# Handing PSUM-to-SBUF copies over one bank at a time in the two attention stages, and moving the value copy earlier on the scalar engine

A Trainium2 kernel in raw Bass, reviewed for correctness before it was run.

## The reference

~~~python
import numpy as np
import jax
import jax.numpy as jnp
def _softmax(x, axis=-1):
    return jax.nn.softmax(x, axis=axis)
def _gelu(x):
    return jax.nn.gelu(x, approximate=True)
def _silu(x):
    return jax.nn.silu(x)
def _sigmoid(x):
    return jax.nn.sigmoid(x)
def _layernorm(x, axis=-1, eps=1e-05):
    m = jnp.mean(x, axis=axis, keepdims=True)
    v = jnp.var(x, axis=axis, keepdims=True)
    return (x - m) / jnp.sqrt(v + eps)
def _scatter_add(tgt, idx, src, axis=0):
    return tgt.at[idx].add(src)
def _segment_sum(src, seg, n):
    return jax.ops.segment_sum(src, seg, n)
kernel_name = 'mk_flamingo_gated_d2_seqx_r8_4e25d2'
def setup_inputs(seed: int=0):
    np.random.seed(seed)
    _w = jnp.asarray
    def _rec_inputs():
        import jax
        import jax.numpy as jnp
        _rk = jax.random.key(seed)
        x = -0.0002928 + 1 * jax.random.normal(jax.random.fold_in(_rk, 1), (64, 64, 128), jnp.float32)
        _lenS = 64 - jax.random.randint(jax.random.fold_in(_rk, 7), (64,), 0, max(1, 64 // 4) + 1, jnp.int32)
        _lenS2 = 64 - jax.random.randint(jax.random.fold_in(_rk, 8), (64,), 0, max(1, 64 // 4) + 1, jnp.int32)
        _ctx_1024P = jax.random.normal(jax.random.fold_in(_rk, 11), (64, 16, 128), jnp.float32)
        _ctx_1024c = jax.random.dirichlet(jax.random.fold_in(_rk, 511), 0.3 * jnp.ones((16,), jnp.float32), (64, 64))
        _ctx_1024t = jnp.einsum('bsk,bkd->bsd', _ctx_1024c, _ctx_1024P)
        _ctx_1024t = _ctx_1024t * jax.lax.rsqrt(jnp.mean(jnp.square(_ctx_1024t)) + 1e-12) * 0.953939
        ctx_1024 = -1.39393e-06 + 0.999914 * (_ctx_1024t + 0.3 * jax.random.normal(jax.random.fold_in(_rk, 611), (64, 64, 128), jnp.float32))
        _validS = jnp.arange(64)[None, :] < _lenS[:, None]
        _validS2 = jnp.arange(64)[None, :] < _lenS2[:, None]
        _causal = jnp.tril(jnp.ones((64, 64), dtype=bool))
        mask_BxSxS2_ff0 = jnp.where(jnp.ones((64, 64, 64), dtype=bool), 0.0, -1000000000.0).astype(jnp.float32)
        _g = jax.random.normal(jax.random.fold_in(_rk, 9001), (2, 2), jnp.float32)
        _g = jnp.sign(_g) * jnp.maximum(jnp.abs(_g), 1.0) + (_g == 0) * 1.0
        g_xattn = _g[0]
        g_ffn = _g[1]
        return (x, ctx_1024, mask_BxSxS2_ff0, g_xattn, g_ffn)
    x, ctx_1024, mask_BxSxS2_ff0, g_xattn, g_ffn = _rec_inputs()
    def _L0_xattn_setup():
        import jax, jax.numpy as jnp
        import numpy as np
        import math
        D = 128
        H = 16
        HD = D // H
        def _split_heads(x, B, L):
            return x.reshape(B, L, H, HD).transpose(0, 2, 1, 3)
        key = jax.random.key(seed)
        ks = jax.random.split(key, 12)
        B, L = (2, 256)
        s = 1.0 / math.sqrt(D)
        inp = {'q': jax.random.normal(ks[0], (B, L, D), jnp.float32), 'k': jax.random.normal(ks[1], (B, L, D), jnp.float32), 'v': jax.random.normal(ks[2], (B, L, D), jnp.float32), 'Wq': jax.random.normal(ks[3], (D, D), jnp.float32) * s, 'bq': jnp.zeros((D,), jnp.float32), 'Wk': jax.random.normal(ks[4], (D, D), jnp.float32) * s, 'bk': jnp.zeros((D,), jnp.float32), 'Wv': jax.random.normal(ks[5], (D, D), jnp.float32) * s, 'bv': jnp.zeros((D,), jnp.float32), 'Wo': jax.random.normal(ks[6], (D, D), jnp.float32) * s, 'bo': jnp.zeros((D,), jnp.float32), 'P': jax.random.normal(ks[7], (H, H), jnp.float32)}
        return inp
    _L0_xattn_all = _L0_xattn_setup()
    _L0_xattn_in = {k: v for k, v in _L0_xattn_all.items() if k in ('Wq', 'bq', 'Wk', 'bk', 'Wv', 'bv', 'Wo', 'bo', 'P')}
    del _L0_xattn_all
    def _L0_ffn_setup():
        import jax, jax.numpy as jnp
        import numpy as np
        B, S, D, F_DIM, E, TOPK = (2, 128, 128, 512, 8, 2)
        key = jax.random.key(seed)
        k0, k1, k2, k3 = jax.random.split(key, 4)
        hidden_states = jax.random.normal(k0, (B, S, D), dtype=jnp.float32)
        router_w = jax.random.normal(k1, (E, D), dtype=jnp.float32) * 0.02
        w1 = jax.random.normal(k2, (E, F_DIM, D), dtype=jnp.float32) * 0.02
        w2 = jax.random.normal(k3, (E, D, F_DIM), dtype=jnp.float32) * 0.02
        expert_scale = jnp.ones((E,), dtype=jnp.float32)
        return {'hidden_states': hidden_states, 'router_w': router_w, 'w1': w1, 'w2': w2, 'expert_scale': expert_scale}
    _L0_ffn_all = _L0_ffn_setup()
    _L0_ffn_in = {k: v for k, v in _L0_ffn_all.items() if k in ('router_w', 'w1', 'w2', 'expert_scale')}
    del _L0_ffn_all
    def _L1_xattn_setup():
        import jax, jax.numpy as jnp
        import numpy as np
        DIM = 128
        CTX_DIM = 128
        HEADS = 16
        DIM_HEAD = 64
        INNER = HEADS * DIM_HEAD
        FF_INNER = 4 * DIM
        EPS = 1e-05
        def layer_norm(x, g, b):
            mu = jnp.mean(x, axis=-1, keepdims=True)
            var = jnp.var(x, axis=-1, keepdims=True)
            return (x - mu) * jax.lax.rsqrt(var + EPS) * g + b
        key = jax.random.key(seed)
        ks = jax.random.split(key, 10)
        b, n, j = (2, 256, 256)
        x = jax.random.normal(ks[0], (b, n, DIM), dtype=jnp.float32)
        context = jax.random.normal(ks[1], (b, j, CTX_DIM), dtype=jnp.float32)
        mask = jnp.zeros((b, n, j), dtype=jnp.float32)
        s = 0.02
        Wq = jax.random.normal(ks[2], (DIM, INNER), dtype=jnp.float32) * s
        Wkv = jax.random.normal(ks[3], (CTX_DIM, 2 * DIM_HEAD), dtype=jnp.float32) * s
        Wout = jax.random.normal(ks[4], (INNER, DIM), dtype=jnp.float32) * s
        W1 = jax.random.normal(ks[5], (DIM, 2 * FF_INNER), dtype=jnp.float32) * s
        W2 = jax.random.normal(ks[6], (FF_INNER, DIM), dtype=jnp.float32) * s
        ln_g = jnp.ones((DIM,), jnp.float32)
        ln_b = jnp.zeros((DIM,), jnp.float32)
        cln_g = jnp.ones((CTX_DIM,), jnp.float32)
        cln_b = jnp.zeros((CTX_DIM,), jnp.float32)
        return {'x': x, 'context': context, 'mask': mask, 'ln_g': ln_g, 'ln_b': ln_b, 'cln_g': cln_g, 'cln_b': cln_b, 'Wq': Wq, 'Wkv': Wkv, 'Wout': Wout, 'W1': W1, 'W2': W2}
    _L1_xattn_all = _L1_xattn_setup()
    _L1_xattn_in = {k: v for k, v in _L1_xattn_all.items() if k in ('ln_g', 'ln_b', 'cln_g', 'cln_b', 'Wq', 'Wkv', 'Wout', 'W1', 'W2')}
    del _L1_xattn_all
    def _L1_ffn_setup():
        import jax, jax.numpy as jnp
        import numpy as np
        D_MODEL = 128
        D_FF = 352
        N_EXPERTS = 8
        key = jax.random.key(seed)
        k_in, k1, k2, k3 = jax.random.split(key, 4)
        scale = 0.02
        inputs = jax.random.normal(k_in, (4, N_EXPERTS * 256, D_MODEL), dtype=jnp.float32)
        w1 = jax.random.normal(k1, (N_EXPERTS, D_MODEL, D_FF), dtype=jnp.float32) * scale
        w3 = jax.random.normal(k3, (N_EXPERTS, D_MODEL, D_FF), dtype=jnp.float32) * scale
        w2 = jax.random.normal(k2, (N_EXPERTS, D_FF, D_MODEL), dtype=jnp.float32) * scale
        return {'inputs': inputs, 'w1': w1, 'w3': w3, 'w2': w2}
    _L1_ffn_all = _L1_ffn_setup()
    _L1_ffn_in = {k: v for k, v in _L1_ffn_all.items() if k in ('w1', 'w3', 'w2')}
    del _L1_ffn_all
    return {'x': x, 'ctx_1024': ctx_1024, 'mask_BxSxS2_ff0': mask_BxSxS2_ff0, 'g_xattn': g_xattn, 'g_ffn': g_ffn, 'L0_xattn_Wq': _L0_xattn_in['Wq'], 'L0_xattn_bq': _L0_xattn_in['bq'], 'L0_xattn_Wk': _L0_xattn_in['Wk'], 'L0_xattn_bk': _L0_xattn_in['bk'], 'L0_xattn_Wv': _L0_xattn_in['Wv'], 'L0_xattn_bv': _L0_xattn_in['bv'], 'L0_xattn_Wo': _L0_xattn_in['Wo'], 'L0_xattn_bo': _L0_xattn_in['bo'], 'L0_xattn_P': _L0_xattn_in['P'], 'L0_ffn_router_w': _L0_ffn_in['router_w'], 'L0_ffn_w1': _L0_ffn_in['w1'], 'L0_ffn_w2': _L0_ffn_in['w2'], 'L0_ffn_expert_scale': _L0_ffn_in['expert_scale'], 'L1_xattn_ln_g': _L1_xattn_in['ln_g'], 'L1_xattn_ln_b': _L1_xattn_in['ln_b'], 'L1_xattn_cln_g': _L1_xattn_in['cln_g'], 'L1_xattn_cln_b': _L1_xattn_in['cln_b'], 'L1_xattn_Wq': _L1_xattn_in['Wq'], 'L1_xattn_Wkv': _L1_xattn_in['Wkv'], 'L1_xattn_Wout': _L1_xattn_in['Wout'], 'L1_xattn_W1': _L1_xattn_in['W1'], 'L1_xattn_W2': _L1_xattn_in['W2'], 'L1_ffn_w1': _L1_ffn_in['w1'], 'L1_ffn_w3': _L1_ffn_in['w3'], 'L1_ffn_w2': _L1_ffn_in['w2']}
def reference(x, ctx_1024, mask_BxSxS2_ff0, g_xattn, g_ffn, L0_xattn_Wq, L0_xattn_bq, L0_xattn_Wk, L0_xattn_bk, L0_xattn_Wv, L0_xattn_bv, L0_xattn_Wo, L0_xattn_bo, L0_xattn_P, L0_ffn_router_w, L0_ffn_w1, L0_ffn_w2, L0_ffn_expert_scale, L1_xattn_ln_g, L1_xattn_ln_b, L1_xattn_cln_g, L1_xattn_cln_b, L1_xattn_Wq, L1_xattn_Wkv, L1_xattn_Wout, L1_xattn_W1, L1_xattn_W2, L1_ffn_w1, L1_ffn_w3, L1_ffn_w2):
    import jax
    import jax.numpy as jnp
    def _L0_xattn_ref(q, k, v, Wq, bq, Wk, bk, Wv, bv, Wo, bo, P):
        import jax, jax.numpy as jnp
        import numpy as np
        import math
        D = 128
        H = 16
        HD = D // H
        def _split_heads(x, B, L):
            return x.reshape(B, L, H, HD).transpose(0, 2, 1, 3)
        B, L, _ = q.shape
        qh = _split_heads(q @ Wq.T + bq, B, L)
        kh = _split_heads(k @ Wk.T + bk, B, L)
        vh = _split_heads(v @ Wv.T + bv, B, L)
        logits = jnp.einsum('bhld,bhmd->bhlm', qh, kh) / math.sqrt(HD)
        logits = jnp.einsum('bhlm,hg->bglm', logits, P)
        attn = jax.nn.softmax(logits, axis=-1)
        out = jnp.einsum('bhlm,bhmd->bhld', attn, vh)
        out = out.transpose(0, 2, 1, 3).reshape(B, L, D)
        return out @ Wo.T + bo
    def _L0_ffn_ref(hidden_states, router_w, w1, w2, expert_scale):
        import jax, jax.numpy as jnp
        import numpy as np
        B, S, D, F_DIM, E, TOPK = (2, 128, 128, 512, 8, 2)
        b, s, d = hidden_states.shape
        xf = hidden_states.reshape(-1, d)
        logits = xf @ router_w.T
        probs = jax.nn.softmax(logits, axis=-1)
        top_w, top_idx = jax.lax.top_k(probs, TOPK)
        top_w = jax.nn.softmax(top_w, axis=-1)
        combine = jnp.sum(jax.nn.one_hot(top_idx, E, dtype=xf.dtype) * top_w[..., None], axis=1)
        h = jax.nn.silu(jnp.einsum('td,efd->tef', xf, w1))
        y = jnp.einsum('tef,edf->ted', h, w2)
        y = y * expert_scale[None, :, None]
        out = jnp.einsum('te,ted->td', combine, y)
        return out.reshape(b, s, d)
    def _L1_xattn_ref(x, context, mask, ln_g, ln_b, cln_g, cln_b, Wq, Wkv, Wout, W1, W2):
        import jax, jax.numpy as jnp
        import numpy as np
        DIM = 128
        CTX_DIM = 128
        HEADS = 16
        DIM_HEAD = 64
        INNER = HEADS * DIM_HEAD
        FF_INNER = 4 * DIM
        EPS = 1e-05
        def layer_norm(x, g, b):
            mu = jnp.mean(x, axis=-1, keepdims=True)
            var = jnp.var(x, axis=-1, keepdims=True)
            return (x - mu) * jax.lax.rsqrt(var + EPS) * g + b
        scale = DIM_HEAD ** (-0.5)
        xn = layer_norm(x, ln_g, ln_b)
        cn = layer_norm(context, cln_g, cln_b)
        b, n, _ = xn.shape
        q = (xn @ Wq).reshape(b, n, HEADS, DIM_HEAD).transpose(0, 2, 1, 3) * scale
        kv = cn @ Wkv
        k, v = jnp.split(kv, 2, axis=-1)
        sim = jnp.einsum('bhid,bjd->bhij', q, k) + mask[:, None, :, :]
        attn = jax.nn.softmax(sim, axis=-1)
        out = jnp.einsum('bhij,bjd->bhid', attn, v)
        out = out.transpose(0, 2, 1, 3).reshape(b, n, INNER) @ Wout
        h = xn @ W1
        val, gate = jnp.split(h, 2, axis=-1)
        out = out + jax.nn.silu(gate) * val @ W2
        return out
    def _L1_ffn_ref(inputs, w1, w3, w2):
        import jax, jax.numpy as jnp
        import numpy as np
        D_MODEL = 128
        D_FF = 352
        N_EXPERTS = 8
        B, T, D = inputs.shape
        E = w1.shape[0]
        C = T // E
        x = inputs.reshape(B, E, C, D)
        gate = jnp.einsum('becd,edf->becf', x, w1)
        up = jnp.einsum('becd,edf->becf', x, w3)
        h = jax.nn.silu(gate) * up
        out = jnp.einsum('becf,efd->becd', h, w2)
        return out.reshape(B, T, D)
    x = x + jnp.tanh(g_xattn[0]) * _L0_xattn_ref(_layernorm(x, axis=-1), ctx_1024, ctx_1024, L0_xattn_Wq, L0_xattn_bq, L0_xattn_Wk, L0_xattn_bk, L0_xattn_Wv, L0_xattn_bv, L0_xattn_Wo, L0_xattn_bo, L0_xattn_P)
    x = x + jnp.tanh(g_ffn[0]) * _L0_ffn_ref(_layernorm(x, axis=-1), L0_ffn_router_w, L0_ffn_w1, L0_ffn_w2, L0_ffn_expert_scale)
    x = x + jnp.tanh(g_xattn[1]) * _L1_xattn_ref(_layernorm(x, axis=-1), ctx_1024, mask_BxSxS2_ff0, L1_xattn_ln_g, L1_xattn_ln_b, L1_xattn_cln_g, L1_xattn_cln_b, L1_xattn_Wq, L1_xattn_Wkv, L1_xattn_Wout, L1_xattn_W1, L1_xattn_W2)
    x = x + jnp.tanh(g_ffn[1]) * _L1_ffn_ref(_layernorm(x, axis=-1), L1_ffn_w1, L1_ffn_w3, L1_ffn_w2)
    return x
_drawn_inputs = setup_inputs
def setup_inputs(seed=0):
    import zlib
    import numpy as np
    out = dict(_drawn_inputs(seed))
    spreads = {'g_ffn': (-1.0, 0.6),
     'L0_xattn_bq': (0.0, 0.1),
     'L0_xattn_bk': (0.0, 2.0),
     'L0_xattn_bv': (0.0, 0.1),
     'L0_xattn_bo': (0.0, 0.1),
     'L0_ffn_expert_scale': (1.0, 0.6),
     'L1_xattn_ln_g': (1.0, 0.6),
     'L1_xattn_ln_b': (0.0, 0.8),
     'L1_xattn_cln_g': (1.0, 0.6),
     'L1_xattn_cln_b': (0.0, 2.0)}
    factors = {'L0_ffn_router_w': 2.906,
     'L1_xattn_Wq': 64.0,
     'L1_xattn_W1': 6.134,
     'L1_xattn_W2': 6.153,
     'L1_ffn_w1': 8.0,
     'L1_ffn_w3': 8.0,
     'L1_ffn_w2': 8.0,
     'L1_xattn_Wkv': 2.992,
     'L1_xattn_Wout': 2.839}
    for name, (base, spread) in spreads.items():
        noise = np.random.default_rng([zlib.crc32(name.encode()), seed]).standard_normal(out[name].shape)
        drawn = base * np.exp(spread * noise) if base else spread * noise
        out[name] = jnp.asarray(drawn.astype(out[name].dtype))
    for name, factor in factors.items():
        out[name] = (out[name] * factor).astype(out[name].dtype)
    return out
~~~

## The kernel before

This version passed the check below.

Parts that the change does not touch are left out, as marked.

~~~python
from contextlib import ExitStack
import concourse.bass as bass
from concourse import mybir
F32 = mybir.dt.float32
ALU = mybir.AluOpType
ACT = mybir.ActivationFunctionType
AX = mybir.AxisListType
D = 128
SEQ = 64
NSEQ = 64
TOK = 128
T = NSEQ * SEQ // TOK
H = 16
HP = H // 2
HD0 = D // H
HD1 = 64
E0 = 8
F0 = 512
FC0 = F0 // 128
REG = NSEQ * SEQ + 128
NS = (2 * NSEQ * SEQ + E0 * 127) // 128 + 1
SPARE = NS - 2 * NSEQ * SEQ // 128
ROWS = E0 * REG + SPARE * 128
GT = 4
G = T // GT
# ... lines 26 to 28 left out
CT = SEQ // E1
MLP = 512
MC = MLP // 128
EPS = 1e-5
assert NS % 2 == 0
KA = 6
OUT1 = 3
LINKS = 7
W_LINKS = 19
VW = 2 * (HD0 + 1)
# ... lines 39 to 54 left out
def build(nc, x, ctx_in, mask, g_xattn, g_ffn, wqT0, bq0, wkT0, bk0, wvT0, bv0, woT0, bo0, P0,
          routerT, w1T0, w2T0, escale, ln_g, ln_b, cln_g, cln_b, wq1, wkv1, wout1, w1m, w2m,
          w1e, w3e, w2e, shape_consts, out, y_rows, o_rows):
    with ExitStack() as ctx:
        def sb(name, *shape, dtype=F32):
            return ctx.enter_context(nc.sbuf_tensor(name, [128, *shape], dtype))
        def sem(name):
            return ctx.enter_context(nc.semaphore(name))
        X = sb("X", T, D)
        MK = sb("MK", T, SEQ)
# ... lines 65 to 94 left out
        PR = sb("PR", T, E0)
        RK = sb("RK", T, E0)
        POS = sb("POS", T, 2)
        MR = sb("MR", T, 2)
        CF = sb("CF", 2, T)
# ... lines 100 to 102 left out
        BF = mybir.dt.bfloat16
# ... lines 104 to 111 left out
        SIZES = {"ac": 13 * 1024 + 512, "bd": 7 * 1024 + 256}
# ... lines 113 to 131 left out
        KE = [part("ac", H, TOK) for _ in range(2)]
        VB = [part("ac", 2, HP, VW) for _ in range(2)]
        Ea = [part("ac", H, SEQ) for _ in range(2)]
        ETa = [part("ac", HP, TOK) for _ in range(2)]
        On = [part("ac", H, HD0) for _ in range(2)]
        OTa = [part("ac", TOK) for _ in range(2)]
# ... lines 138 to 161 left out
        ST = [part("bd", D) for _ in range(2)]
        yTs = [part("bd", TOK) for _ in range(2)]
        Th = [part("bd", F0) for _ in range(2)]
        U = [part("bd", F0) for _ in range(2)]
        UT = [part("bd", FC0, TOK) for _ in range(2)]
        OT = [part("bd", D) for _ in range(2)]
# ... lines 168 to 174 left out
        QT = [part("ac", HP, TOK) for _ in range(2)]
        KB = [part("ac", 2, 2, SEQ) for _ in range(2)]
        VC = [part("ac", 2, 2, HD1) for _ in range(2)]
# ... lines 178 to 189 left out
        ZT = part("bd", T * TOK)
# ... lines 191 to 196 left out
        RT = part("ac", T * TOK)
        PS = ctx.enter_context(nc.psum_tensor("PS", [128, 8, 512], F32))
# ... lines 199 to 213 left out
        a_ked = sem("a_ked"); a_kep = sem("a_kep"); a_kea = sem("a_kea"); a_s = sem("a_s"); a_mx = sem("a_mx"); a_sub = sem("a_sub"); a_exp = sem("a_exp")
        a_te = sem("a_te"); a_et = sem("a_et"); a_av = sem("a_av"); a_rc = sem("a_rc"); a_on = sem("a_on"); a_to = sem("a_to")
        a_ot = sem("a_ot"); a_pr = sem("a_pr"); a_res = sem("a_res")
        y_st = sem("y_st"); y_mv = sem("y_mv"); y_eps = sem("y_eps"); y_rstd = sem("y_rstd"); y_saved = sem("y_saved")
# ... lines 218 to 230 left out
        c_ch = sem("c_ch"); c_ch2 = sem("c_ch2"); c_add = sem("c_add"); c_mv = sem("c_mv"); c_eps = sem("c_eps"); c_rstd = sem("c_rstd"); c_xn = sem("c_xn"); c_tin = sem("c_tin"); c_xc = sem("c_xc")
        c_kv = sem("c_kv"); c_kve = sem("c_kve"); c_q = sem("c_q"); c_qe = sem("c_qe"); c_s = sem("c_s"); c_mx = sem("c_mx")
        c_sub = sem("c_sub"); c_exp = sem("c_exp"); c_sum = sem("c_sum"); c_inv = sem("c_inv"); c_nrm = sem("c_nrm"); c_te = sem("c_te"); c_et = sem("c_et")
        c_o = sem("c_o"); c_ot = sem("c_ot"); c_h = sem("c_h"); c_t = sem("c_t"); c_g = sem("c_g"); c_u = sem("c_u"); c_out = sem("c_out"); c_res = sem("c_res")
# ... lines 235 to 242 left out
        XC = ((0, 2), (2, 8), (8, 16), (16, T))
        N_FIRST, N_SMALL = 6, 15
# ... lines 245 to 406 left out
                    pool.tensor_tensor(dst_[u][:, 8:9], dst_[u][:, 7:8], eps[:, 0:1], ALU.add).then_inc(d_eps, 1)
                    pool.wait_ge(d_eps, t + 1)
                    pool.tensor_tensor(dst_[u][:, 9:10], dst_[u][:, 8:9], minus_half[:, 0:1], ALU.pow).then_inc(d_rstd, 1)
            def divide(t, u):
                if live(t):
                    pool.wait_ge(c_inv, t + 1)
                    pool.tensor_tensor(Ec[u], Ec[u], cinv[u].unsqueeze(2).to_broadcast([128, H, SEQ]), ALU.mult).then_inc(c_nrm, 1)
            def gather(t, u):
                if live(t):
                    after(pool, gathered[u], t * 16 - 16 * u)
                    pool.tensor_copy(ixs[u][:, :], POS[:, bass.ts(t, 1), :].squeeze(1)).then_inc(g_ix, 1)
                    pool.wait_ge(g_ix, t + 1)
                    after(pool, g_sum, t - 1)
                    pool.tensor_tensor(pool_spare[:, :], eps[:, 0:1], eps[:, 0:1], ALU.add)
                    for r in range(2):
                        pool.indirect_dma_start(Gt[u][:, r, :], None, o_rows, bass.IndirectOffsetOnAxis(ap=ixs[u][:, r:r + 1], axis=0)).then_inc(gathered[u], 16)
            def step_c(s, u):
                divide(s, u)
                rstd_c(s + 2, u, 0)
                rstd_c(s + 2, u, 1)
                rstd_z(s - 2, u)
                gather(s + 4, u)
            for u in range(2):
                pool.wait_ge(scattered[u], 16 * T)
                pool.wait_ge(w_link, W_LINKS)
                pool.wait_ge(o_stored[u], 8 * NS)
            pipelined(pool, step_c, 4, 2, lo=6)
        @block.scalar
        def _(act):
            act.wait_ge(const_ready, 1)
            def out_t_copy(t, u):
                if live(t):
                    act.wait_ge(a_to, t + 1)
                    act.activation(OTa[u], PS[:, 7, 0:128], ACT.Identity, bias=bias0[:, 2:3]).then_inc(a_ot, 1)
            def in_copy(t, u):
                if live(t):
                    act.wait_ge(a_tin, t + 1)
                    after(act, a_qkv, t - 1)
                    act.copy(xcT[u][:, 0:2, :], PS[:, 0, 0:256].rearrange("p (a b) -> p a b", a=2)).then_inc(a_xc, 1)
                    act.copy(xcT[u][:, 2:4, :].rearrange("p b (k m) -> p b k m", k=2),
                             PS[:, 0, 128:256].rearrange("p (b m) -> p b m", b=2).unsqueeze(2).to_broadcast([128, 2, 2, SEQ])).then_inc(a_xc, 1)
            def e_t_copy(t, u):
                if live(t):
                    act.wait_ge(a_te, t + 1)
                    act.copy(ETa[u], PS[:, 4:6, :].rearrange("p a (b c) -> p (a b) c", b=4)).then_inc(a_et, 1)
            def qk_copy(t, u):
                if live(t):
                    act.wait_ge(a_qk, t + 1)
                    after(act, a_ked, t - 1)
                    after(act, a_kep, t - 1)
                    after(act, a_kea, t - 1)
                    act.activation(kT[u], PS[:, 1, 128:256], ACT.Identity, bias=bk_scaled[:, 0:1], scale=HD0 ** -0.5).then_inc(a_k, 1)
                    act.activation(qT[u], PS[:, 1, 0:128], ACT.Identity, bias=bias0[:, 0:1]).then_inc(a_q, 1)
            def scale_k(t, u):
                if live(t):
                    act.wait_ge(a_k, t + 1)
                    for g in range(HP - KA, HP):
                        m = act.activation(KE[u][:, g, :], kT[u], ACT.Identity, scale=Pc[:, g:g + 1])
                    m.then_inc(a_kea, 1)
            def v_copy(t, u):
                if live(t):
                    act.wait_ge(a_qkv, t + 1)
                    after(act, a_av, t - 1)
                    v = PS[:, 1, 256:512].rearrange("p (b t k d) -> p b t k d", b=2, t=HP, k=2)
                    vb = VB[u].rearrange("p b t (k d) -> p b t k d", k=2)
                    for k in range(2):
                        act.copy(vb[64 * k:64 * k + 64, :, :, k, 0:HD0], v[64 * k:64 * k + 64, :, :, k, :]).then_inc(a_v, 1)
            def exps(t, u):
                if live(t):
                    act.wait_ge(a_sub, t + 1)
                    act.activation(Ea[u], Ea[u], ACT.Exp).then_inc(a_exp, 1)
            def y_copy(t, u):
                if live(t):
                    act.wait_ge(y_tin, t + 1)
                    after(act, r_logits, t - 1)
                    act.copy(yt[u], PS[:, 0, 256:384]).then_inc(y_t, 1)
            def router_exp(t):
                if live(t):
                    act.wait_ge(r_shift, t + 2)
                    after(act, r_rank, t * LINKS - (2 * LINKS - 6))
                    act.activation(ex, lg, ACT.Exp).then_inc(r_exp, 2)
            def step(s, u):
                if known(s) and s == 0:
                    act.wait_ge(small_loaded, 16 * N_SMALL)
                    act.activation(gates[:, :], rawg[:, :], ACT.Tanh).then_inc(gates_ready, 1)
                if u == 0:
                    router_exp(s - 6)
                v_copy(s, u)
                out_t_copy(s - 2, u)
                qk_copy(s + 1, 1 - u)
                e_t_copy(s - 1, 1 - u)
                scale_k(s + 1, 1 - u)
                in_copy(s + 2, u)
                y_copy(s - 3, 1 - u)
                exps(s, u)
            act.wait_ge(vb_zero, 6)
            pipelined(act, step, 2, 9, lo=10)
            def tanh_b(i, u):
                if live(i, NS):
                    act.wait_ge(b_h, i + 1)
                    after(act, b_u, i - 1)
                    act.activation(Th[u], PS[:, 1 + u, :], ACT.Tanh, scale=0.5).then_inc(b_t, 1)
            def u_t_copy(i, u):
                if live(i, NS):
                    act.wait_ge(b_tu, i + 1)
                    after(act, b_y, i - 1)
                    act.copy(UT[u], PS[:, 3 + u, :].rearrange("p (c t) -> p c t", c=FC0)).then_inc(b_uT, 1)
            def step_b(s, u):
                tanh_b(s, u)
                u_t_copy(s - 1, 1 - u)
                if known(s) and s == 1:
                    act.wait_ge(w_dif, 1)
                    act.activation(cw[:, 1, :], cw[:, 0, :], ACT.Exp).then_inc(w_exp, 1)
            act.wait_ge(map_ready, 3)
            pipelined(act, step_b, 0, 1, n=NS)
            def in_copy_c(t, u):
                if live(t):
                    act.wait_ge(c_tin, t + 1)
                    after(act, c_h, t - 1)
                    act.activation(xcT2[u][:, 0, :], PS[:, 0, 0:128], ACT.Identity, bias=lnv[:, 1:2], scale=lnv[:, 0:1]).then_inc(c_xc, 1)
                    act.activation(xcT2[u][:, 1, :], PS[:, 0, 128:256], ACT.Identity, bias=lnv[:, 3:4], scale=lnv[:, 2:3]).then_inc(c_xc, 1)
                    act.activation(xcT2[u][:, 2:4, :].rearrange("p b (k m) -> p b k m", k=2),
                                   PS[:, 0, 128:256].rearrange("p (b m) -> p b m", b=2).unsqueeze(2).to_broadcast([128, 2, 2, SEQ]),
                                   ACT.Identity, bias=lnv[:, 3:4], scale=lnv[:, 2:3]).then_inc(c_xc, 1)
            def kv_copy(t, u):
                if live(t):
                    act.wait_ge(c_kv, t + 1)
                    after(act, c_o, t - 1)
                    for k in range(2):
                        q = slice(64 * k, 64 * k + 64)
                        act.mul(KB[u][q, :, k, :], PS[q, 1, 0:128].rearrange("p (b m) -> p b m", b=2), HD1 ** -0.5).then_inc(c_kve, 1)
                        act.copy(VC[u][q, :, k, :], PS[q, 1, 128:384].rearrange("p (b k d) -> p b k d", b=2, k=2)[:, :, k, :]).then_inc(c_kve, 1)
            def z_copy(t, u):
                if live(t):
                    act.wait_ge(d_tz, t + 1)
                    act.copy(ZT[:, bass.ts(t, 128)], PS[:, 1, 384:512]).then_inc(d_zt, 1)
            def q_copy(t, u):
                if live(t):
                    act.wait_ge(c_q, t + 1)
                    act.copy(QT[u], PS[:, 2:4, :].rearrange("p a (b c) -> p (a b) c", b=4)).then_inc(c_qe, 1)
            def exps_c(t, u):
                if live(t):
                    act.wait_ge(c_sub, t + 1)
                    act.activation(Ec[u], Ec[u], ACT.Exp).then_inc(c_exp, 1)
            def e_t_copy_c(t, u):
                if live(t):
                    act.wait_ge(c_te, t + 1)
                    act.copy(ETc[u], PS[:, 6:8, :].rearrange("p a (b c) -> p (a b) c", b=4)).then_inc(c_et, 1)
            def tanh_c(t, u):
                if live(t):
                    act.wait_ge(c_h, t + 1)
                    act.activation(tg[u], PS[:, 3, :].rearrange("p (a b) -> p a b", a=MC), ACT.Tanh, scale=0.5).then_inc(c_t, 1)
            def o_t_copy(t, u):
                if live(t):
                    act.wait_ge(c_o, t + 1)
                    act.copy(OTc[u].rearrange("p t (b l) -> p b t l", b=2),
                             PS[:, 6:8, :].rearrange("p b (t l) -> p b t l", t=HP)).then_inc(c_ot, 1)
            def step_c(s, u):
                e_t_copy_c(s - 1, 1 - u)
                in_copy_c(s + 1, 1 - u)
                tanh_c(s, u)
                exps_c(s, u)
                o_t_copy(s - 1, 1 - u)
                kv_copy(s + 1, 1 - u)
                z_copy(s - 3, 1 - u)
                q_copy(s + 1, 1 - u)
            act.wait_ge(kb_zero, 4)
            pipelined(act, step_c, 1, 3, lo=6)
            for j in range(E1 * 3):
                n = F1C[j % 3][1]
                act.wait_ge(d_h, j + 1)
                after(act, d_u, j - 1)
                act.activation(Td[j % 2][0:n, :], PS[0:n, 2 * (j % 2), :], ACT.Tanh, scale=0.5).then_inc(d_t, 1)
        @block.vector
        def _(dve):
            for p in range(2):
                dve.memset(VB[p], 0.0).then_inc(vb_zero, 1)
            dve.wait_ge(vb_zero, 2)
            for p in range(2):
                dve.memset(VB[p][0:64, :, :, HD0:HD0 + 1], 1.0).then_inc(vb_zero, 1)
                dve.memset(VB[p][64:128, :, :, VW - 1:VW], 1.0).then_inc(vb_zero, 1)
            dve.wait_ge(first_loaded, 16 * N_FIRST)
            dve.tensor_scalar(bk_scaled[:, :], bias0[:, 1:2], HD0 ** -0.5, None, ALU.mult).then_inc(const_ready, 1)
# ... lines 590 to 638 left out
            def route(t, k):
                if not live(t):
                    return
                L = PS[:, 6, 256:272].rearrange("p (k e) -> p k e", k=2)
                P = PS[:, 6, 272:288].rearrange("p (k e) -> p k e", k=2)
# ... lines 644 to 654 left out
                    dve.reciprocal(lsum, lsum).then_inc(r_rank, 2)
                if k == 4:
                    ranked(t, 2)
                    dve.tensor_tensor(pair(PR, t), ex, lsum.unsqueeze(2).to_broadcast(v3), ALU.mult).then_inc(r_rank, 2)
                if k == 5:
                    ranked(t, 3)
                    dve.tensor_tensor(dif, pair(PR, t).unsqueeze(2).to_broadcast(v4), pair(PR, t).unsqueeze(3).to_broadcast(v4), ALU.subtract).then_inc(r_rank, 2)
                if k == 6:
                    ranked(t, 4)
                    dve.scalar_tensor_tensor(tie, dif, 0.0, tri[:, :, :].unsqueeze(1).to_broadcast(v4), ALU.is_equal, ALU.mult).then_inc(r_rank, 2)
                if k == 7:
                    ranked(t, 5)
                    dve.scalar_tensor_tensor(dif, dif, 0.0, tie, ALU.is_gt, ALU.add).then_inc(r_rank, 2)
                if k == 8:
                    ranked(t, 6)
                    dve.reduce_sum(pair(RK, t), dif, AX.X).then_inc(r_rank, 2)
                if k == 9:
                    ranked(t, 7)
                    after(dve, r_count, t)
                    dve.tensor_scalar(ohb[:, :, :], pair(RK, t), 2.0, None, ALU.is_lt).then_inc(r_two, 2)
                if k == 10:
                    dve.wait_ge(r_count, t + 2)
                    after(dve, r_counted, t)
                    dve.tensor_tensor(slot, P, rows_used[:, :].unsqueeze(1).to_broadcast(v3), ALU.add).then_inc(r_slot, 2)
                if k == 11:
                    dve.wait_ge(r_slot, t * 3 + 2)
                    dve.tensor_tensor(rows_used[:, :], rows_used[:, :], PS[:, 6, 288:296], ALU.add).then_inc(r_counted, 2)
                    for r in range(2):
                        dve.scalar_tensor_tensor(picked[:, :, r, :], pair(RK, t), float(r), slot, ALU.is_equal, ALU.mult).then_inc(r_slot, 2)
                if k == 12:
                    dve.wait_ge(r_slot, t * 3 + 6)
                    dve.reduce_sum(pair(POS, t), picked, AX.X).then_inc(r_pos, 2)
            def normalise(t, u):
                if live(t):
                    dve.wait_ge(a_rstd, t + 1)
                    after(dve, a_tin, t - 1)
                    dve.tensor_scalar(xn[u], xtile(t), stat[u][:, 6:7], stat[u][:, 9:10], ALU.subtract, ALU.mult).then_inc(a_xn, 1)
            def softmax(t, u):
                if live(t):
                    S = PS[:, 2:4, :].rearrange("p a (g m) -> p (a g) m", g=8)
                    dve.wait_ge(a_s, t + 1)
                    dve.reduce_max(mx[u], S, AX.X).then_inc(a_mx, 1)
                    dve.wait_ge(a_mx, t + 1)
                    after(dve, a_te, t - 1)
                    dve.tensor_tensor(Ea[u], S, mx[u].unsqueeze(2).to_broadcast([128, H, SEQ]), ALU.subtract).then_inc(a_sub, 1)
            def scale_k(t, u):
                if live(t):
                    dve.wait_ge(a_k, t + 1)
                    for g in range(HP - KA):
                        m = dve.tensor_scalar(KE[u][:, g, :], kT[u], Pc[:, g:g + 1], None, ALU.mult)
                    m.then_inc(a_ked, 1)
            def normalise_out(t, u):
                if live(t):
                    O = PS[:, 6, 0:HP * VW].rearrange("p (g d) -> p g d", g=H)
                    dve.wait_ge(a_av, t + 1)
                    dve.reciprocal(rs[u], O[:, :, HD0]).then_inc(a_rc, 1)
                    dve.wait_ge(a_rc, t + 1)
                    after(dve, a_to, t - 1)
                    dve.tensor_tensor(On[u], O[:, :, 0:HD0], rs[u].unsqueeze(2).to_broadcast([128, H, HD0]), ALU.mult).then_inc(a_on, 1)
            def residual(t):
                if live(t):
                    dve.wait_ge(a_pr, t + 1)
                    dve.wait_ge(a_xb, t + 1)
                    dve.scalar_tensor_tensor(xtile(t), PS[:, 7, 128:256], gates[:, 0:1], xtile(t), ALU.mult, ALU.add).then_inc(a_res, 1)
            def step(s, u):
                for i, first in enumerate((-1, 4, 9), 1):
                    if known(s) and s == first:
                        dve.wait_ge(x_loaded[i], 16)
                softmax(s, u)
                if u == 0:
                    route(s - 6, 2)
                normalise(s + 2, u)
                if u == 0:
                    route(s - 6, 3)
                normalise_y(s - 3, 1 - u)
                if u == 0:
                    route(s - 6, 4)
                scale_k(s + 1, 1 - u)
                if known(s) and s == 0:
                    late_constants()
                if u == 0:
                    route(s - 6, 5)
                residual(s - 2)
                if u == 0:
                    route(s - 6, 6)
                stats(s + 3, s - 2, u)
                if u == 0:
# ... lines 742 to 870 left out
            def softmax_c(t, u):
                if live(t):
                    S = PS[:, 4:6, :].rearrange("p a (g m) -> p (a g) m", g=8)
# ... lines 874 to 925 left out
            ZR = RT.rearrange("p (b s) -> p b s", s=SEQ)
# ... lines 927 to 938 left out
                    expert_out(j // 3 - 1)
            expert_out(E1 - 1)
            for g in range(G):
                dve.wait_ge(d_tr, g + 1)
                dve.tensor_tensor(X[:, g * GT:(g + 1) * GT, :], PS[:, 6 + g % 2, :].rearrange("p (k d) -> p k d", k=GT),
                                  X[:, g * GT:(g + 1) * GT, :], ALU.add).then_inc(d_x, 1)
        @block.tensor
        def _(pe):
            def scores(t, u):
                if live(t):
                    pe.wait_ge(a_q, t + 1)
                    pe.wait_ge(a_ked, t + 1)
                    pe.wait_ge(a_kep, t + 1)
                    pe.wait_ge(a_kea, t + 1)
                    after(pe, a_sub, t)
                    for h in range(2):
                        for b in range(2):
                            m = pe.matmul(PS[64 * b:64 * b + 64, 2 + h, :].rearrange("p (g m) -> p g m", m=SEQ),
                                          qT[u][:, 64 * b:64 * b + 64],
                                          KE[u][:, 8 * h:8 * h + 8, 64 * b:64 * b + 64], start=True, stop=True)
                    m.then_inc(a_s, 1)
            def turn_out(t, u):
                if live(t):
                    pe.wait_ge(a_on, t + 1)
                    after(pe, a_res, t)
                    pe.transpose(PS[:, 7, 0:128], On[u].rearrange("p g d -> p (g d)"), ident[:, :]).then_inc(a_to, 1)
            def turn_y(t, u):
                if live(t):
                    pe.wait_ge(y_n, t + 1)
                    after(pe, a_xc, t * 2 + 10 if not known(t) else min(2 * T, t * 2 + 10))
                    after(pe, y_t, t)
                    pe.transpose(PS[:, 0, 256:384], yn[u], ident[:, :]).then_inc(y_tin, 1)
            def turn_in(t, u):
                if live(t):
                    pe.wait_ge(a_xn, t + 1)
                    after(pe, a_xc, t * 2)
                    after(pe, y_t, t - 5)
                    pe.wait_ge(ctx_loaded[u], t * 8 + (16 - 8 * u))
                    pe.transpose(PS[:, 0, 0:128], xn[u], ident[:, :])
                    pe.transpose(PS[:, 0, 128:256], cxb[u][:, :], ident[:, :]).then_inc(a_tin, 1)
            def turn_e(t, u):
                if live(t):
                    pe.wait_ge(a_exp, t + 1)
                    after(pe, a_et, t)
                    for k in range(HP):
                        m = pe.transpose(PS[:, 4 + k // 4, 128 * (k % 4):128 * (k % 4) + 128],
                                         Ea[u][:, 2 * k:2 * k + 2, :].rearrange("p g m -> p (g m)"), ident[:, :])
                    m.then_inc(a_te, 1)
            def project(t, u):
                if live(t):
                    pe.wait_ge(a_xc, t * 2 + 2)
                    after(pe, a_v, t * 2)
                    pe.matmul(PS[:, 1, 128:256], wk0_sb[:, :], xcT[u][:, 1, :], start=True, stop=True)
                    pe.matmul(PS[:, 1, 0:128], wq0_sb[:, :], xcT[u][:, 0, :], start=True, stop=True).then_inc(a_qk, 1)
            def project_v(t, u):
                if live(t):
                    pe.wait_ge(a_q, t + 1)
                    for b in range(2):
                        m = pe.matmul(PS[:, 1, 256 + 128 * b:384 + 128 * b], xcT[u][:, 2 + b, :], wv0_sb[:, :], start=True, stop=True)
                    m.then_inc(a_qkv, 1)
            def project_out(t, u):
                if live(t):
                    pe.wait_ge(a_ot, t + 1)
                    pe.matmul(PS[:, 7, 128:256], OTa[u], wo0_sb[:, :], start=True, stop=True).then_inc(a_pr, 1)
            def values(t, u):
                if live(t):
                    pe.wait_ge(a_et, t + 1)
                    pe.wait_ge(a_v, t * 2 + 2)
                    for k in range(HP):
                        for b in range(2):
                            m = pe.matmul(PS[64 * b:64 * b + 64, 6, VW * k:VW * k + VW], ETa[u][:, k, 64 * b:64 * b + 64],
                                          VB[u][:, b, k, :], start=True, stop=True)
                    m.then_inc(a_av, 1)
            def bank6_free(s, u):
                def upto(n):
                    return max(0, min(T, n)) if known(s) else n
                after(pe, a_on, upto(s - 1))
                after(pe, r_shift, upto(s - 4 - u))
                after(pe, r_counted, upto(s - 6 - u))
            def router(t, u):
                if live(t):
                    pe.wait_ge(y_t, t + 1)
                    pe.matmul(PS[:, 6, 256 + E0 * u:256 + E0 * u + E0], yt[u], router_sb[:, :], start=True, stop=True).then_inc(r_logits, 1)
            def count(t):
                if live(t):
                    pe.wait_ge(r_two, t + 2)
                    pe.matmul(PS[:, 6, 272:280], before_bf[:, :], ohb[:, 0, :], start=True, stop=True)
                    pe.matmul(PS[:, 6, 280:288], before_bf[:, :], ohb[:, 1, :], start=True, stop=False)
                    pe.matmul(PS[:, 6, 280:288], ones_bf[:, :], ohb[:, 0, :], start=False, stop=True)
                    pe.matmul(PS[:, 6, 288:296], ones_bf[:, :], ohb[:, 0, :], start=True, stop=False)
                    pe.matmul(PS[:, 6, 288:296], ones_bf[:, :], ohb[:, 1, :], start=False, stop=True).then_inc(r_count, 2)
            def step(s, u):
                if known(s) and s == 1:
                    pe.wait_ge(small_loaded, 16 * N_SMALL)
                    pe.wait_ge(route_const, 4)
                scores(s, u)
                turn_out(s - 2, u)
                project(s + 1, 1 - u)
                turn_e(s - 1, 1 - u)
                project_out(s - 2, u)
                project_v(s + 1, 1 - u)
                bank6_free(s, u)
                router(s - 4, u)
                if u == 1:
                    count(s - 7)
                values(s - 1, 1 - u)
                turn_y(s - 3, 1 - u)
                turn_in(s + 2, u)
            pe.wait_ge(first_loaded, 16 * N_FIRST)
            pe.wait_ge(ident_ready, 2)
            pipelined(pe, step, 2, 9, lo=10)
            def turn_slot(i, u):
                if live(i, NS):
# ... lines 1052 to 1075 left out
                    after(pe, b_o, i - 1)
                    for c in range(FC0):
                        m = pe.matmul(PS[:, 5 + u, 0:D], UT[u][:, c, :], w2_sb[:, bass.ds(e, 1), c, :].squeeze(1), start=(c == 0), stop=(c == FC0 - 1))
                    m.then_inc(b_y, 1)
            def step_b(s, u):
                if u == 0:
                    load_experts(s)
                up(s, u, experts[2 + u])
                turn_slot(s + 1, 1 - u)
                turn_u(s - 1, 1 - u)
                down(s - 2, u, experts[u])
            pe.wait_ge(w0_loaded, 16 * 2 * E0)
            pe.wait_ge(map_ready, 3)
            pe.wait_ge(r_counted, T)
            pipelined(pe, step_b, 1, 2, n=NS)
            def turn_in_c(t, u):
                if live(t):
                    pe.wait_ge(c_xn, t + 1)
                    after(pe, c_xc, t * 3)
                    after(pe, c_res, t - 2)
                    pe.transpose(PS[:, 0, 0:128], xn2[u][:, 0, :], ident[:, :])
                    pe.transpose(PS[:, 0, 128:256], xn2[u][:, 1, :], ident[:, :]).then_inc(c_tin, 1)
            def turn_z(t, u):
                if live(t):
                    pe.wait_ge(d_zn, t + 1)
                    after(pe, c_kve, t * 4 + 16 if not known(t) else min(4 * T, t * 4 + 16))
                    after(pe, d_zt, t)
                    pe.transpose(PS[:, 1, 384:512], zn[u], ident[:, :]).then_inc(d_tz, 1)
            def keys_values(t, u):
                if live(t):
                    pe.wait_ge(c_xc, t * 3 + 3)
                    after(pe, c_kve, t * 4)
                    after(pe, d_zt, t - 4)
                    pe.matmul(PS[:, 1, 0:128], wkv_sb[:, 0:128], xcT2[u][:, 1, :], start=True, stop=True)
                    for b in range(2):
                        m = pe.matmul(PS[:, 1, 128 + 128 * b:256 + 128 * b], xcT2[u][:, 2 + b, :], wkv_sb[:, 128:256], start=True, stop=True)
                    m.then_inc(c_kv, 1)
            def queries(t, u):
                if live(t):
                    after(pe, c_u, t)
                    for k in range(HP):
                        m = pe.matmul(PS[:, 2 + k // 4, 128 * (k % 4):128 * (k % 4) + 128], wq1_sb[:, 128 * k:128 * k + 128],
                                      xcT2[u][:, 0, :], start=True, stop=True)
                    m.then_inc(c_q, 1)
            def scores_c(t, u):
                if live(t):
                    pe.wait_ge(c_qe, t + 1)
                    pe.wait_ge(c_kve, t * 4 + 4)
                    after(pe, c_sub, t)
                    for k in range(HP):
                        for b in range(2):
                            m = pe.matmul(PS[64 * b:64 * b + 64, 4 + k // 4, 128 * (k % 4):128 * (k % 4) + 128],
                                          QT[u][:, k, 64 * b:64 * b + 64], KB[u][:, b, :, :].rearrange("p k m -> p (k m)"),
                                          start=True, stop=True)
                    m.then_inc(c_s, 1)
            def turn_e_c(t, u):
                if live(t):
                    pe.wait_ge(c_nrm, t + 1)
                    after(pe, c_ot, t)
                    for k in range(HP):
                        m = pe.transpose(PS[:, 6 + k // 4, 128 * (k % 4):128 * (k % 4) + 128],
                                         Ec[u][:, 2 * k:2 * k + 2, :].rearrange("p g m -> p (g m)"), ident[:, :])
                    m.then_inc(c_te, 1)
            def mlp_up(t, u):
                if live(t):
                    pe.wait_ge(c_qe, t + 1)
                    for k in range(2 * MC):
                        m = pe.matmul(PS[:, 2 + k // 4, 128 * (k % 4):128 * (k % 4) + 128], w1m_sb[:, 128 * k:128 * k + 128],
                                      xcT2[u][:, 0, :], start=True, stop=True)
                    m.then_inc(c_h, 1)
            def values_c(t, u):
                if live(t):
                    pe.wait_ge(c_et, t + 1)
                    for b in range(2):
                        m = pe.matmul(PS[:, 6 + b, :].rearrange("p (t l) -> p t l", t=HP), VC[u][:, b, :, :].rearrange("p k d -> p (k d)"),
                                      ETc[u][:, :, 64 * b:64 * b + 64], start=True, stop=True)
                    m.then_inc(c_o, 1)
            def project_c(t, u, first):
                if live(t):
                    if first:
                        pe.wait_ge(c_u, t + 1)
                        after(pe, c_res, t)
                        for k in range(MC):
                            pe.matmul(PS[:, 0, 256:384], Uc[u][:, k, :], w2m_sb[:, k, :], start=(k == 0), stop=False)
                        pe.wait_ge(c_ot, t + 1)
                    for k in range(0, OUT1) if first else range(OUT1, HP):
                        m = pe.matmul(PS[:, 0, 256:384], OTc[u][:, k, :], wout_sb[:, k, :], start=False, stop=(k == HP - 1))
                    if not first:
                        m.then_inc(c_out, 1)
            def step_c(s, u):
                scores_c(s, u)
                turn_e_c(s - 1, 1 - u)
                turn_in_c(s + 1, 1 - u)
                mlp_up(s, u)
                values_c(s - 1, 1 - u)
                turn_z(s - 3, 1 - u)
                keys_values(s + 1, 1 - u)
                project_c(s - 1, 1 - u, True)
                queries(s + 1, 1 - u)
                project_c(s - 1, 1 - u, False)
            pe.wait_ge(w1l_loaded, 16 * 4 * 8)
            pe.wait_ge(b_o, NS)
            pe.wait_ge(const_ready, 5)
            pipelined(pe, step_c, 1, 3, lo=6)
            Z = ZT.rearrange("p (b s) -> p b s", s=SEQ)
            def up_d(j):
                e, (f, n) = j // 3, F1C[j % 3]
                after(pe, d_u, j - 1)
                z = Z[:, :, e * CT:(e + 1) * CT]
# ... lines 1185 to 1208 left out
def kernel(**inputs):
# ... lines 1210 to 1236 left out
    for name, v in laid:
        v = np.ascontiguousarray(v)
        arrays[name] = v
        args.append(nc.dram_tensor(name, v.shape, mybir.dt.from_np(v.dtype), kind="ExternalInput").ap())
    args.append(nc.dram_tensor("out", a["x"].shape, F32, kind="ExternalOutput").ap())
    for name, rows in (("y_rows", ROWS), ("o_rows", NS * 128)):
        args.append(nc.dram_tensor(name, [rows, D], F32).ap())
# ... lines 1244 to 1247 left out
~~~

## The change

The change shortens the wait between the tensor engine and the scalar engine in both attention stages. The transposed probabilities of the first stage and the queries of the second each fill two PSUM banks. Each bank now gets its own semaphore count, so the copy of the first bank can start while the second is being filled, and the consuming matmuls can start on the first half of the copied tile. The value copy of the first stage moves from the start of step `s` to the end of step `s - 1`, ahead of the exponentials, so that `project` finds bank 1 free sooner.

~~~diff
--- before.py
+++ after.py
@@ -446,10 +446,11 @@
                     act.copy(xcT[u][:, 2:4, :].rearrange("p b (k m) -> p b k m", k=2),
                              PS[:, 0, 128:256].rearrange("p (b m) -> p b m", b=2).unsqueeze(2).to_broadcast([128, 2, 2, SEQ])).then_inc(a_xc, 1)
             def e_t_copy(t, u):
                 if live(t):
-                    act.wait_ge(a_te, t + 1)
-                    act.copy(ETa[u], PS[:, 4:6, :].rearrange("p a (b c) -> p (a b) c", b=4)).then_inc(a_et, 1)
+                    for h in range(2):
+                        act.wait_ge(a_te, t * 2 + (h + 1))
+                        act.copy(ETa[u][:, 4 * h:4 * h + 4, :], PS[:, 4 + h, :].rearrange("p (b c) -> p b c", b=4)).then_inc(a_et, 1)
             def qk_copy(t, u):
                 if live(t):
                     act.wait_ge(a_qk, t + 1)
                     after(act, a_ked, t - 1)
@@ -490,15 +491,15 @@
                     act.wait_ge(small_loaded, 16 * N_SMALL)
                     act.activation(gates[:, :], rawg[:, :], ACT.Tanh).then_inc(gates_ready, 1)
                 if u == 0:
                     router_exp(s - 6)
-                v_copy(s, u)
                 out_t_copy(s - 2, u)
                 qk_copy(s + 1, 1 - u)
                 e_t_copy(s - 1, 1 - u)
                 scale_k(s + 1, 1 - u)
                 in_copy(s + 2, u)
                 y_copy(s - 3, 1 - u)
+                v_copy(s + 1, 1 - u)
                 exps(s, u)
             act.wait_ge(vb_zero, 6)
             pipelined(act, step, 2, 9, lo=10)
             def tanh_b(i, u):
@@ -541,10 +542,11 @@
                     act.wait_ge(d_tz, t + 1)
                     act.copy(ZT[:, bass.ts(t, 128)], PS[:, 1, 384:512]).then_inc(d_zt, 1)
             def q_copy(t, u):
                 if live(t):
-                    act.wait_ge(c_q, t + 1)
-                    act.copy(QT[u], PS[:, 2:4, :].rearrange("p a (b c) -> p (a b) c", b=4)).then_inc(c_qe, 1)
+                    for h in range(2):
+                        act.wait_ge(c_q, t * 2 + (h + 1))
+                        act.copy(QT[u][:, 4 * h:4 * h + 4, :], PS[:, 2 + h, :].rearrange("p (b c) -> p b c", b=4)).then_inc(c_qe, 1)
             def exps_c(t, u):
                 if live(t):
                     act.wait_ge(c_sub, t + 1)
                     act.activation(Ec[u], Ec[u], ACT.Exp).then_inc(c_exp, 1)
@@ -694,9 +696,9 @@
                     S = PS[:, 2:4, :].rearrange("p a (g m) -> p (a g) m", g=8)
                     dve.wait_ge(a_s, t + 1)
                     dve.reduce_max(mx[u], S, AX.X).then_inc(a_mx, 1)
                     dve.wait_ge(a_mx, t + 1)
-                    after(dve, a_te, t - 1)
+                    after(dve, a_te, t * 2 - 2)
                     dve.tensor_tensor(Ea[u], S, mx[u].unsqueeze(2).to_broadcast([128, H, SEQ]), ALU.subtract).then_inc(a_sub, 1)
             def scale_k(t, u):
                 if live(t):
                     dve.wait_ge(a_k, t + 1)
@@ -978,13 +980,14 @@
                     pe.transpose(PS[:, 0, 128:256], cxb[u][:, :], ident[:, :]).then_inc(a_tin, 1)
             def turn_e(t, u):
                 if live(t):
                     pe.wait_ge(a_exp, t + 1)
-                    after(pe, a_et, t)
+                    after(pe, a_et, t * 2)
                     for k in range(HP):
                         m = pe.transpose(PS[:, 4 + k // 4, 128 * (k % 4):128 * (k % 4) + 128],
                                          Ea[u][:, 2 * k:2 * k + 2, :].rearrange("p g m -> p (g m)"), ident[:, :])
-                    m.then_inc(a_te, 1)
+                        if k % 4 == 3:
+                            m.then_inc(a_te, 1)
             def project(t, u):
                 if live(t):
                     pe.wait_ge(a_xc, t * 2 + 2)
                     after(pe, a_v, t * 2)
@@ -1001,11 +1004,12 @@
                     pe.wait_ge(a_ot, t + 1)
                     pe.matmul(PS[:, 7, 128:256], OTa[u], wo0_sb[:, :], start=True, stop=True).then_inc(a_pr, 1)
             def values(t, u):
                 if live(t):
-                    pe.wait_ge(a_et, t + 1)
                     pe.wait_ge(a_v, t * 2 + 2)
                     for k in range(HP):
+                        if k % 4 == 0:
+                            pe.wait_ge(a_et, t * 2 + (k // 4 + 1))
                         for b in range(2):
                             m = pe.matmul(PS[64 * b:64 * b + 64, 6, VW * k:VW * k + VW], ETa[u][:, k, 64 * b:64 * b + 64],
                                           VB[u][:, b, k, :], start=True, stop=True)
                     m.then_inc(a_av, 1)
@@ -1115,15 +1119,17 @@
                     after(pe, c_u, t)
                     for k in range(HP):
                         m = pe.matmul(PS[:, 2 + k // 4, 128 * (k % 4):128 * (k % 4) + 128], wq1_sb[:, 128 * k:128 * k + 128],
                                       xcT2[u][:, 0, :], start=True, stop=True)
-                    m.then_inc(c_q, 1)
+                        if k % 4 == 3:
+                            m.then_inc(c_q, 1)
             def scores_c(t, u):
                 if live(t):
-                    pe.wait_ge(c_qe, t + 1)
                     pe.wait_ge(c_kve, t * 4 + 4)
                     after(pe, c_sub, t)
                     for k in range(HP):
+                        if k % 4 == 0:
+                            pe.wait_ge(c_qe, t * 2 + (k // 4 + 1))
                         for b in range(2):
                             m = pe.matmul(PS[64 * b:64 * b + 64, 4 + k // 4, 128 * (k % 4):128 * (k % 4) + 128],
                                           QT[u][:, k, 64 * b:64 * b + 64], KB[u][:, b, :, :].rearrange("p k m -> p (k m)"),
                                           start=True, stop=True)
@@ -1137,9 +1143,9 @@
                                          Ec[u][:, 2 * k:2 * k + 2, :].rearrange("p g m -> p (g m)"), ident[:, :])
                     m.then_inc(c_te, 1)
             def mlp_up(t, u):
                 if live(t):
-                    pe.wait_ge(c_qe, t + 1)
+                    pe.wait_ge(c_qe, t * 2 + 2)
                     for k in range(2 * MC):
                         m = pe.matmul(PS[:, 2 + k // 4, 128 * (k % 4):128 * (k % 4) + 128], w1m_sb[:, 128 * k:128 * k + 128],
                                       xcT2[u][:, 0, :], start=True, stop=True)
                     m.then_inc(c_h, 1)
~~~

## The check

The check is the build for the chip, then a run in the instruction-level simulator with its race detector on. The run must end, and the outputs must be finite and agree with the reference within bounds. The ways it can end:

A. it passes
B. a data race: two accesses to the same memory (SBUF, PSUM or DRAM) that nothing orders, a PSUM bank conflict among them
C. a semaphore race: a wait that different increments can meet, or an increment or clear that is not ordered with a wait and can change what the wait sees
D. deadlock or hang: instructions wait on each other for ever, whether the build finds the cycle, the simulator stops, or the run times out
E. NaN or inf turns up in an output or on the way
F. wrong values: finite, but they differ from the reference by more than the check allows
G. a read of memory that was never written or still holds another tile's data, or an access out of bounds
H. the build refuses the kernel: no space, an operand or instruction that the hardware rules do not allow, or a check of the builder such as low-precision accumulation
I. the chip stops the program with an error

## The review, before the run

**Order of risk.** Four semaphores change rate (`a_te`, `a_et`, `c_q`, `c_qe`), and one copy moves in the scalar engine's order. A stale count or a lost ordering edge would be the fault to find.

**`a_te`, now 2 per tile.**
- `turn_e` increments at `k % 4 == 3`, so after k = 3 (bank 4 complete) and k = 7 (bank 5 complete).
- `e_t_copy` waits for `t * 2 + (h + 1)`: for t = 0 that is 1, then 2. It reads `PS[:, 4 + h, :]`, the bank just finished. While ACT reads bank 4, PE writes only bank 5.
- DVE overwrites `Ea[u]` after `a_te >= t * 2 - 2`. Tile t-2 ends at 2(t-2)+2 = 2t-2, which is exact. For t = 0 the count is -2; the old form already passed -1 to `after`.

**`a_et`, now 2 per tile.**
- `turn_e` waits for `t * 2`, so both halves of tile t-1 are out of banks 4 and 5.
- `values` waits for 2t+1 before k = 0 and 2t+2 before k = 4. `ETa` slots 0..3 and 4..7 match the two copies.
- `ETa[u]` is rewritten only after `turn_e(t)`, which follows `values(t - 2)` in PE order.

**Bank 6.** `values` may start earlier than before. `bank6_free` still precedes it and names `a_on`, `r_shift` and `r_counted`. `a_av` still rides on the last matmul, so DVE readers behind `a_av` see all of it.

**`c_q` and `c_qe`, now 2 per tile.**
- `queries` increments after bank 2 and after bank 3, and `q_copy` reads `PS[:, 2 + h, :]`.
- `scores_c` waits for 2t+1 and 2t+2 around the `QT` halves.
- `mlp_up` overwrites banks 2 and 3 after `t * 2 + 2`, both copies.
- `QT[u]` is rewritten after `queries(t)`, which follows `scores_c(t - 2)` on PE.

**Moved `v_copy(s + 1, 1 - u)`.**
- Tile 0 is copied in step -1. The pipeline starts at -2, and u = 1 there gives buffer 0.
- Bank 1: `project_v(s + 1)` is in PE step s, and `a_qkv >= s + 2` orders the read after it. The next writer, `project(s + 2)`, waits for `a_v >= 2(s + 2)`, which includes this copy.
- `VB`: `after(act, a_av, t - 1)` with t = s+1 asks for `values(s - 1)`, the last reader of that parity.
- Deadlock: in ACT, `in_copy(s + 2)` already waits for `turn_in(s + 2)`, the last PE work of step s. `project_v(s + 1)` and `values(s - 1)` precede it on PE, so the moved waits add no new blocking. At the tail, `y_copy(s - 3)` gives the same cover through `turn_y`. `values(s - 1)` needs `v_copy(s - 1)`, now in ACT step s-2, and `e_t_copy(s - 1)`, earlier in ACT step s.
- Lost edge: `a_v >= 2(s + 1)` no longer implies `exps(s - 1)`. `turn_e(s - 1)` waits on `a_exp` itself, and `router` and `turn_y` name `y_t`.

**Stage ends.** `values(T - 1)` has waited for `a_v` = 64 and `a_et` = 64, so the next stage's PE writes to banks 1 and 4 are ordered after the ACT reads.

**Shapes and numerics.** Both sides of each half copy are [128, 4, 128]. The arithmetic is unchanged. The new wait values have the same form as `t * 2 + 2` and `t * 16 - 16 * u`, already used with a loop variable.

**Semaphore ownership.** PE alone increments `a_te` and `c_q`; ACT alone increments `a_et` and `c_qe`. Several increments per tile already occur in `a_xc`, `c_xc` and `c_kve`.

**Least trust.** The parts not shown (DVE and pool code among them) could hold a wait on one of the four semaphores at the old rate, which would be met too early. The visible roles give none of those engines a reason to use one: DVE's use of `a_te` in `softmax` is converted, and `QT` and `ETa` pass only between ACT and PE. A smaller doubt is register use for the extra wait values inside the runtime loops.

Chances: A 88, B 4, C 1, D 3, E 0.5, F 1, G 0.5, H 2, I 0.

Forecast: A

## The result

The version passed the check.

## Which parts matter

Each of these was run through the same check:

- the change without its part at lines 450 to 451 (from `act.wait_ge(a_te, t + 1)`) of the kernel before: failed with a data race ("PsumBankConflict: PSUM bank conflict (core 0): Activation READ(PS) and the earlier PE WRITE(PS) both use PSUM bank 5, partitions 0-31, and nothing orders them: the earlier instruction is PE instruction #32 and engine Activation is only synchronized with PE instructions through #28. Two engines may not access one 2048-byte PSUM bank within the same 32-partition quadrant at the same time, reads included and whether or not their bytes overlap (here partitions 0-127 on PE and 0-127 on Activation): the bank is one single-ported RAM per partition and the hardw")
- the change without its part at lines 545 to 698 (from `act.wait_ge(c_q, t + 1)`) of the kernel before: failed with a data race ("PsumBankConflict: PSUM bank conflict (core 0): Activation READ(PS) and the earlier PE WRITE(PS) both use PSUM bank 3, partitions 0-31, and nothing orders them: the earlier instruction is PE instruction #2029 and engine Activation is only synchronized with PE instructions through #2025. Two engines may not access one 2048-byte PSUM bank within the same 32-partition quadrant at the same time, reads included and whether or not their bytes overlap (here partitions 0-127 on PE and 0-127 on Activation): the bank is one single-ported RAM per partition and the h")
- the change without its part at lines 1005 to 1122 (from `pe.wait_ge(a_et, t + 1)`) of the kernel before: failed with a data race ("RaceCondition: Single-core race (core 0) / READ(arena_ac) without proper synchronization with prior op WRITE(arena_ac) which is Activation instruction #32, but this READ is only synchronized with Activation instructions through #31. / Prior Instruction I-1491 : ACT TensorCopy wait:S[a_te]>=2 out=[dt.float32@arena_ac_set+9024:[[13824, 128], [1, 512]]] in=[dt.float32@PS_set+2560:[[4096, 128], [1, 512]]]  update:S[a_et]++1")

## Why

**Transposed probabilities, PE to ACT.** `turn_e` now increments `a_te` after k = 3 and k = 7, so one count stands for one finished bank. `e_t_copy` waits `t * 2 + (h + 1)` and reads only `PS[:, 4 + h, :]`. Keeping the old wait `t + 1` with one copy over both banks lets count 1 release tile 0 while bank 5 is still being written. The run without lines 450 to 451 shows that: a conflict on bank 5, with PE at #32 and ACT synchronized only through #28. The four instructions between match the second group of four transposes.

**Queries, PE to ACT.** `q_copy` follows the same scheme on banks 2 and 3 with `c_q`. The run without the part from line 545 fails the same way on bank 3, #2029 against #2025.

**Copied halves, ACT to PE.** `values` waits `t * 2 + (k // 4 + 1)` on `a_et` before each group of four. With the old single wait of `t + 1`, tile 0 passes after the first copy, and the matmuls from k = 4 can read a half of `ETa` not yet written. The run without the part from line 1005 reports the missing order: the read is synchronized through ACT #31, while the copy that waits `a_te` for 2, from bank 5, is #32. `scores_c` on `c_qe` has the same form. It lies in the same left-out part, but that run stopped at the arena read, so its own necessity was not shown.

**Converted counts that other waits already cover.** By the printed order, three of the new counts add no ordering:
- `softmax(t)` waits for `a_s` at t + 1. `scores(t)` runs on PE after `turn_e(t - 2)`, so the reader of the old `Ea[u]` is finished. The run from line 545 also left out the new `a_te` count at line 698 and reported only bank 3, which agrees but does not prove it.
- `turn_e(t)` follows `values(t - 1)` on PE, which has already waited for `a_et` at 2t.
- `mlp_up(t)` follows `scores_c(t)` on PE, which has already waited for `c_qe` at 2t + 2.

The last two were not run separately.

**The moved `v_copy(s + 1, 1 - u)` (not run alone).** It waits for `a_qkv`, which `project_v(s + 1)` raises in PE step s, and that matmul waits for `a_q` from `qk_copy(s + 1)`. In ACT order `qk_copy(s + 1)` comes first, then `v_copy`. Placed ahead of it, ACT would wait for PE's `project_v` while PE waited for the `qk_copy` queued behind.

`VB` reuse works alike. `v_copy(s + 1)` needs `a_av` from `values(s - 1)`, which needs `e_t_copy(s - 1)`, earlier in the same ACT step. The next writer of bank 1, `project(s + 2)`, waits for `a_v` at 2(s + 2), which counts both value copies of tile s + 1.

**Not settled.** Nothing shown measures whether the kernel got faster. The left-out lines are covered only by the pass of the whole version.

## On a chip

The per-bank handover relies on `a_te` and `c_q` being attached to the transpose or matmul itself; the Trainium skill's page "PSUM — Partial Sum Buffer" says such an update fires on completion, and that two engines overlapping in the same bank and 32-partition quadrant on the chip end with an error status and mostly wrong reads. The skill's page "VectorE: DVE Perf Modes" also warns that high-rate semaphore increments from one engine can deadlock another on trn2 and says to space dense completion increments from several engines, and this change adds increments on PE and ACT; nothing shown tests that on a chip.

## The review in hindsight

The forecast of A was right. The deciding step was pairing each new increment rate with every visible wait, for example "`e_t_copy` waits for `t * 2 + (h + 1)`: for t = 0 that is 1, then 2" together with "While ACT reads bank 4, PE writes only bank 5", which holds as between banks 4 and 5; PE may be writing other banks by then. The left-out runs broke at the waits in `e_t_copy`, `q_copy` and `values`, all of which the review had counted.

The argument for the moved copy was also sound: `in_copy(s + 2)` already waits for PE work that follows `project_v(s + 1)` and `values(s - 1)`, and `y_copy(s - 3)` gives that cover at the tail.

One thing was left unsaid, with no effect on the forecast. The review treated all converted counts alike, although those in `softmax`, `turn_e` and `mlp_up` repeat ordering that other waits together with PE's program order already give.

## What to carry to other kernels

When a semaphore goes from one increment per tile to two, recount every wait on it. A consumer left at the old count `t + 1` is released after the first half of tile 0, and for later tiles the count can be met before the tile's first half is done; the three left-out runs show two results: a PSUM bank conflict, and a read that nothing orders after the copy of its half.

When splitting a PSUM handover by bank, check that each copy reads only the bank its count covers and that the next write to that bank waits for the copy, because the conflict is judged per bank and quadrant rather than per byte.
